# A change to a kernel

A Trainium2 kernel in raw Bass. Each change is traced through the code before it is run; then its result is given, and at the end why.

## The inputs

From the reference program:

~~~python
kernel_name = 'mk_xattn_ffn_d2_seqx_r8_66b887'
~~~

The reference program's inputs, by name, type and shape:

~~~text
x: float32 [4, 256, 512]
ctx_4096: float32 [4, 1601, 512]
L0_xattn_Wq: float32 [512, 512]
L0_xattn_bq: float32 [512]
L0_xattn_Wk: float32 [512, 512]
L0_xattn_bk: float32 [512]
L0_ffn_w_up: float32 [2048, 512]
L0_ffn_w_down: float32 [512, 2048]
L1_xattn_Wq: float32 [512, 4096]
L1_xattn_Wk: float32 [512, 512]
L1_xattn_Wv: float32 [512, 512]
L1_xattn_Wo: float32 [4096, 512]
L1_ffn_base_W: float32 [512, 512]
L1_ffn_gate_W: float32 [28, 512]
L1_ffn_lora_A: float32 [28, 8, 512]
L1_ffn_lora_B: float32 [28, 512, 8]
~~~

## The kernel

This version passes the check below. Parts that the changes do not touch are left out, as marked.

~~~python
import concourse.bass as bass
from concourse import mybir
from contextlib import ExitStack
import math
fp32 = mybir.dt.float32
fp16 = mybir.dt.float16
bf16 = mybir.dt.bfloat16
u32 = mybir.dt.uint32
ALU = mybir.AluOpType
ACT = mybir.ActivationFunctionType
AX = mybir.AxisListType
NB = 4
NTOK = 256
QT = NTOK // 128
NT = NB * QT
D = 512
DC = D // 128
# ... lines 18 to 23 stand in the diff
CTX_SLOTS = 12
KVH = 4
GRP = 8
HD = 128
NK = NTOK + NC
KT1 = -(-NK // 128)
NCP = NC + NC % 2
NKP = NTOK + NCP
NE, RANK, TOPK_SCALE = 28, 8, 2.0
NR = NE * RANK
EPS = 1e-5
MAGIC = 1.5 * 2.0 ** 23
SX = 64.0
SW = 1024.0
SQ = 512.0
SP_ = 4096.0
def banks(n):
    return [(o, min(512, n - o)) for o in range(0, n, 512)]
CUT0 = banks(NC)
CUT_TILES = [range(4 * j, min(4 * j + 4, KT0)) for j in range(len(CUT0))]
def mm3(nc, out, a, b, start, stop):
    nc.tensor.matmul(out, a[0], b[0], start=start, stop=False)
    nc.tensor.matmul(out, a[0], b[1], start=False, stop=False)
    return nc.tensor.matmul(out, a[1], b[0], start=False, stop=stop)
class Chain:
    def __init__(self, eng, sem, base=0):
        self.eng, self.sem, self.base, self.n = eng, sem, base, 0
    def __call__(self, ins):
        self.n += 1
        ins.then_inc(self.sem, 1)
        self.eng.wait_ge(self.sem, self.base + self.n)
def row_moments(nc, K, n):
    return nc.vector.bn_stats(K["st"][:, bass.ds(n, 1), :].rearrange("p a c -> p (a c)"),
                              K["x"][:, bass.ds(n, 1), :].rearrange("p a d -> p (a d)"))
def layer_norm_var(nc, chain, K, stats, s_var, moments):
    mv, ve, yh = stats
    for n in moments:
        last = row_moments(nc, K, n)
    if moments:
        chain(last)
    for n in range(NT):
        last = nc.vector.bn_aggr(mv[:, n, :], K["st"][:, n, :])
# ... lines 66 to 98 left out
def build(nc, x, ctx4, Wq0, bq0, Wk0, bk0, Wup, Wdn, Wq1, Wk1, Wv1, Wo1, baseW, gateW, loraA, loraB, out):
    k_scr = nc.dram_tensor("k_scr", (NB, KVH, 128, 2 * NCP), fp16, kind="Internal").ap()
    v_scr = nc.dram_tensor("v_scr", (NB, KVH, 128, KT0 * 2 * HD), fp16, kind="Internal").ap()
    wq_scr = nc.dram_tensor("wq_scr", (KVH, 8, 128, 2 * 512), fp16, kind="Internal").ap()
    wo_scr = nc.dram_tensor("wo_scr", (KVH, 8, 128, 2 * 512), fp16, kind="Internal").ap()
    with ExitStack() as keep:
        def sbk(name, shape, dt):
            return keep.enter_context(nc.sbuf_tensor(name, shape, dt))
        ps = keep.enter_context(nc.psum_tensor("ps", [128, 8, 512], fp32))
# ... lines 108 to 117 left out
        with ExitStack() as a:
            M = {
                "m": a.enter_context(nc.sbuf_tensor("m_split", [128, 2, DC, 512], fp16)),
                "qb": a.enter_context(nc.sbuf_tensor("q_bias", [128, DC], fp32)),
                "wb": a.enter_context(nc.sbuf_tensor("wb_split", [128, 2, DC], fp16)),
                "c0": a.enter_context(nc.sbuf_tensor("c0", [128, 1], fp32)),
                "ctx": a.enter_context(nc.sbuf_tensor("ctx_raw", [128, CTX_SLOTS, D], fp32)),
                "prob": a.enter_context(nc.sbuf_tensor("prob0", [128, NC], fp32)),
                "upT": a.enter_context(nc.sbuf_tensor("up_T", [128, FC, DC, 128], bf16)),
                "tot": a.enter_context(nc.sbuf_tensor("tot", [128, 2, 6], fp32)),
                "ones": a.enter_context(nc.sbuf_tensor("ones", [128, 1], fp32)),
                "nat": a.enter_context(nc.sbuf_tensor("ctx_nat", [128, 2, KT0, D], fp16)),
                "ctT": a.enter_context(nc.sbuf_tensor("ctx_T", [128, 2, KT0, DC, 128], fp16)),
                "loaded": [a.enter_context(nc.semaphore(f"ctx_loaded{j}")) for j in range(len(CUT0))],
                "turned": [a.enter_context(nc.semaphore(f"ctx_turned{j}")) for j in range(len(CUT0))],
                "vst": a.enter_context(nc.sbuf_tensor("v_stage", [128, 2, KVH, 4, 2, HD], fp16)),
                "xq": a.enter_context(nc.sbuf_tensor("xq", [128, QT, D], bf16)),
                "xqT": a.enter_context(nc.sbuf_tensor("xqT", [128, QT, DC, 128], bf16)),
                "x_turned": [a.enter_context(nc.semaphore(f"token_turned{i}")) for i in range(2)],
                "sx": a.enter_context(nc.sbuf_tensor("sxf", [128, QT, 3], fp32)),
                "unit": a.enter_context(nc.sbuf_tensor("unit", [128, QT], fp32)),
                "f_stats": stats_tiles(lambda name, shape, dt: a.enter_context(nc.sbuf_tensor(name, shape, dt)), "f"),
                "f_var": a.enter_context(nc.semaphore("token_var")),
                "f_pow": a.enter_context(nc.semaphore("token_pow")),
                "f_chain": a.enter_context(nc.semaphore("token_chain")),
                "xq_ready": a.enter_context(nc.semaphore("token_ready")),
                "unit_ready": a.enter_context(nc.semaphore("token_unit")),
                "wv_loaded": a.enter_context(nc.semaphore("wv_loaded")),
                "xln_ready": a.enter_context(nc.semaphore("xln_ready")),
                "nat_hi": a.enter_context(nc.semaphore("nat_hi")),
                "nat_lo": a.enter_context(nc.semaphore("nat_lo")),
                "stats": stats_tiles(lambda name, shape, dt: a.enter_context(nc.sbuf_tensor(name, shape, dt)), "0"),
            }
            M["wv_raw"] = M["vst"][:, 0].rearrange("p h t s n -> p (h t s n)").bitcast(fp32).rearrange("p (c n) -> p c n", c=DC)
# ... lines 152 to 154 left out
            attention0(nc, ps, K, M, ctx4, Wq1, Wo1, Wup, Wdn, k_scr, v_scr, wq_scr, wo_scr)
            ffn0(nc, ps, K, M)
        attention1(nc, ps, K, k_scr, v_scr, wq_scr, wo_scr)
        ffn1(nc, ps, K, baseW, gateW, loraA, loraB, out)
def context_rows(kt):
    return 128 if kt < KT0 - 1 else REST
def load_context(sp, M, ctx4, b, j):
    t0, t1 = CUT_TILES[j][0], CUT_TILES[j][-1] + 1
    if j < len(CUT_TILES) - 1:
        sp.dma_start(M["ctx"][:, t0 % CTX_SLOTS:t0 % CTX_SLOTS + 4, :],
                     ctx4[b:b + 1, t0 * 128:t1 * 128, :].rearrange("a (t p) d -> p (a t) d", p=128)
                     ).then_inc(M["loaded"][j], 16)
    else:
        sp.dma_start(M["ctx"][0:REST, t0 % CTX_SLOTS, :],
                     ctx4[b:b + 1, t0 * 128:NC, :].rearrange("a p d -> p (a d)")
                     ).then_inc(M["loaded"][j], 16)
def load_context_rest(sp, M, ctx4, b):
    sp.wait_ge(M["nat_lo"], b * KT0 + CUT_TILES[0][-1] + 1)
    load_context(sp, M, ctx4, b, 3)
def turn_context(sp, M, b, j):
    t0, t1 = CUT_TILES[j][0], CUT_TILES[j][-1] + 1
    for s, ready in enumerate((M["nat_hi"], M["nat_lo"])):
        sp.wait_ge(ready, b * KT0 + t1)
        sp.dma_start_transpose(M["ctT"][:, s, t0:t1].rearrange("p t c n -> p (t c) n"),
                               M["nat"][:, s, t0:t1, :].rearrange("p t d -> p (t d)")).then_inc(M["turned"][j], 16)
def context_cut(M, s, j, i):
    if j == len(CUT0) - 1:
        return M["ctT"][:, s, KT0 - 1, i, 0:REST]
# ... lines 183 to 198 left out
def prepare(nc, ps, K, M, x, ctx4, Wq0, bq0, Wk0, bk0, Wk1, Wv1):
    with ExitStack() as c:
        def sb(name, shape, dt):
            return c.enter_context(nc.sbuf_tensor(name, shape, dt))
        def sem(name):
            return c.enter_context(nc.semaphore(name))
# ... lines 205 to 208 left out
        s_w = [sem(f"p_w{i}") for i in range(3)]
        s_var, s_pow, s_ch = sem("p_var"), sem("p_pow"), sem("p_ch")
        s_b, s_xin, s_id, s_hi, s_lo, s_m, s_mh, s_ml, s_col, s_wb = (
            sem(n) for n in ("p_b", "p_x", "p_id", "p_hi", "p_lo", "p_m", "p_mh", "p_ml", "p_col", "p_wb"))
# ... lines 213 to 224 left out
        def _(pool):
            nc.gpsimd.memset(M["nat"][64:128, :, KT0 - 1, :], 0.0).then_inc(s_id, 1)
# ... lines 227 to 299 left out
        def _(pe):
            pe.wait_ge(s_lo, 2)
            for i in range(DC):
                for d in range(DC):
                    last = mm3(nc, ps[:, i, :], [spl[:, 0, h, d, i * 128:(i + 1) * 128] for h in range(2)],
# ... lines 305 to 316 left out
def attention0(nc, ps, K, M, ctx4, Wq1, Wo1, Wup, Wdn, k_scr, v_scr, wq_scr, wo_scr):
    with ExitStack() as c:
        def sb(name, shape, dt):
            return c.enter_context(nc.sbuf_tensor(name, shape, dt))
        def sem(name):
            return c.enter_context(nc.semaphore("a_" + name))
# ... lines 323 to 325 left out
        pT = sb("probT0", [128, 2, KT0, 128], fp16)
        kst = sb("k_stage", [128, 2, 2, NCP], fp16)
        vst = M["vst"]
# ... lines 329 to 339 left out
        NG = -(-KT0 // 4)
# ... lines 341 to 346 left out
        p_order += [("v", kt) for kt in range(KT0)]
# ... lines 348 to 352 left out
        VPARTS = [(0, 4), (4, 8), (8, KT0 - 1), (KT0 - 1, KT0)]
        NP = 16
        CH = 3 * QT + 3 * QT
        f_loaded = [sem(f"f_loaded{i}") for i in range(2)]
        f_half, f_used, f_total, f_totalled = sem("f_half"), sem("f_used"), sem("f_total"), sem("f_totalled")
        f_turned = [sem(f"f_turned{i}") for i in range(2)]
        t_ready, t_hi, t_free = sem("t_ready"), sem("t_hi"), [sem(f"t_free{i}") for i in range(2)]
        p_ready, p_hi, p_free = sem("p_ready"), sem("p_hi"), [sem(f"p_free{i}") for i in range(2)]
        chain_s = sem("chain")
        q_hi, q_lo = sem("q_hi"), sem("q_lo")
        s_ready, s_free, bias_ready = sem("s_ready"), sem("s_free"), sem("bias_ready")
        k_staged, v_staged = sem("k_staged"), sem("v_staged")
        k_stored, v_stored = ([sem(f"{n}_stored{i}") for i in range(2)] for n in "kv")
        wv_hi, wv_lo = sem("wv_hi"), sem("wv_lo")
        w_hi, w_scaled, w_lo, padded = sem("w_hi"), sem("w_scaled"), sem("w_lo"), sem("padded")
        w_loaded, w_stored = [sem(f"w_loaded{i}") for i in range(2)], [sem(f"w_stored{i}") for i in range(2)]
# ... lines 369 to 374 left out
        def cut_out(bank, j):
            return bank[:, 0:REST] if j == len(CUT0) - 1 else bank.rearrange("p (t n) -> p t n", n=128)
# ... lines 377 to 390 left out
        def _(sp):
# ... lines 392 to 407 left out
                sp.dma_start_transpose(dst, tern[:, n % 2]).then_inc(f_turned[n % 2], 16)
            def ffn_weights(b, n):
                if b >= 2:
                    turn_piece(b, n)
                if n + 2 < NFP:
                    ffn_piece(b, n + 2)
            def key_store(b, h):
                sp.wait_ge(k_staged, b * KVH + h + 1)
                sp.dma_start(k_scr[b, h], kst[:, h % 2].rearrange("p s n -> p (s n)")).then_inc(k_stored[h % 2], 16)
            def batch(b):
                if b == 0:
                    for n in (2, 3):
                        turn_context(sp, M, 0, n)
                ffn_piece(b, 0)
                ffn_piece(b, 1)
                if b < NB - 1:
                    sp.wait_ge(M["nat_lo"], (b + 1) * KT0)
                    for j in range(3):
                        load_context(sp, M, ctx4, b + 1, j)
                ffn_weights(b, 0)
                ffn_weights(b, 1)
                key_store(b, 0)
                key_store(b, 1)
                ffn_weights(b, 2)
                key_store(b, 2)
                ffn_weights(b, 3)
                ffn_weights(b, 4)
                key_store(b, 3)
                ffn_weights(b, 5)
                ffn_weights(b, 6)
                ffn_weights(b, 7)
                for j in range(len(CUT_TILES)):
                    if j < 2:
                        value_stores(b, j)
                    if b < NB - 1:
                        if j == 0:
                            load_context_rest(sp, M, ctx4, b + 1)
                        sp.wait_ge(p_ready, p_at(b, "v", CUT_TILES[j][-1]))
                        turn_context(sp, M, b + 1, j)
                if b == NB - 1:
                    for n in range(2):
                        sp.wait_ge(M["xq_ready"], n + 1)
# ... lines 450 to 466 stand in the diff
        def _(pool):
            nc.gpsimd.memset(kst[:, :, :, NC - 1:NCP], 0.0).then_inc(padded, 1)
            def load_piece(n):
                if n >= 2:
                    pool.wait_ge(w_lo, n - 1)
                pool.dma_start(wraw[:, n % 2, :], piece(n)[0]).then_inc(w_loaded[n % 2], 16)
            load_piece(0)
            load_piece(1)
            for n in range(NB * NP):
                s = n % 2
                pool.wait_ge(w_loaded[s], 16 * (n // 2 + 1))
                if n >= 2:
                    pool.wait_ge(w_stored[s], 16 * (n // 2))
                nc.gpsimd.tensor_scalar(wspl[:, s, 0, :], wraw[:, s, :], SW, None, ALU.mult).then_inc(w_hi, 1)
                pool.wait_ge(w_hi, n + 1)
                nc.gpsimd.tensor_scalar(wraw[:, s, :], wraw[:, s, :], SW, None, ALU.mult).then_inc(w_scaled, 1)
                pool.wait_ge(w_scaled, n + 1)
                nc.gpsimd.tensor_tensor(wspl[:, s, 1, :], wraw[:, s, :], wspl[:, s, 0, :], ALU.subtract).then_inc(w_lo, 1)
                if n + 2 < NB * NP:
                    load_piece(n + 2)
                pool.wait_ge(w_lo, n + 1)
                pool.dma_start(piece(n)[1], wspl[:, s].rearrange("p s n -> p (s n)")).then_inc(w_stored[s], 16)
            pool.wait_ge(M["f_var"], 1)
            nc.gpsimd.tensor_tensor(M["f_stats"][2][:, 0, :], M["f_stats"][1][:, :], K["mhalf"][:, :],
                                    ALU.pow).then_inc(M["f_pow"], 1)
        @block.scalar
# ... lines 493 to 500 stand in the diff
                    act.wait_ge(bias_ready, b * QT + q + 1)
                for j in some:
                    o, w = CUT0[j]
                    nc.scalar.activation(prob[:, o:o + w], ps[:, j, 0:w], ACT.Exp, bias=mx[:, q, 6:7],
                                         scale=1.0 / (SQ * SX), accum_out=rs[:, q, j:j + 1]).then_inc(s_free, 1)
            def keys_hi(b, h, some=range(4)):
                if some[0] == 0:
                    act.wait_ge(k_stored[h % 2], 16 * (2 * b + h // 2 + 1))
                for j in some:
                    o, w = CUT0[j]
                    act.wait_ge(p_ready, p_at(b, "k", h, j))
                    nc.scalar.activation(kst[:, h % 2, 0, o:o + w], pbank(pj["k", h, j])[:, 0:w], ACT.Copy,
                                         scale=1.0 / SW).then_inc(p_hi, 1)
            def probs_hi(b, q, groups=range(NG)):
                for g in groups:
                    t = min(4, KT0 - 4 * g)
                    r = rows(4 * g)
                    act.wait_ge(t_ready, t_at(b, "p", q, g))
                    nc.scalar.activation(pT[0:r, 0, 4 * g:4 * g + t, :],
                                         tbank(tj["p", q, g])[0:r, 0:t * 128].rearrange("p (t n) -> p t n", t=t),
                                         ACT.Copy, scale=SP_).then_inc(t_hi, 1)
            def query(b, i):
                n = pj["q", i]
                act.wait_ge(p_ready, p_at(b, "q", i))
                nc.scalar.activation(q32[:, i, :], pbank(n)[:, 0:NTOK], ACT.Identity, bias=M["qb"][:, i:i + 1],
                                     scale=SQ / math.sqrt(D) / (SX * SW)).then_inc(p_free[n % 2], 1)
            def query_hi(b, i):
                n = pj["q", i]
                act.wait_ge(p_free[n % 2], b * (PJ // 2) + n // 2 + 2)
                nc.scalar.activation(qT[:, 0, i, :], q32[:, i, :], ACT.Copy).then_inc(q_hi, 1)
            def batch(b, more):
                keys_hi(b, 0, (0,))
                keys_hi(b, 1, (0,))
                for q in range(QT):
                    act.wait_ge(t_ready, t_at(b, "ln", q))
                    nc.scalar.activation(xT[:, 0, :, q * 128:(q + 1) * 128],
                                         tbank(tj["ln", q]).rearrange("p (c n) -> p c n", c=DC), ACT.Copy,
                                         scale=SX).then_inc(t_hi, 1)
                keys_hi(b, 0, (1,))
                keys_hi(b, 1, (1,))
                for i in range(DC):
                    query(b, i)
                    query_hi(b, i)
                    if i == 1:
                        keys_hi(b, 0, (2,))
                        keys_hi(b, 1, (2,))
                keys_hi(b, 0, (3,))
                keys_hi(b, 1, (3,))
                keys_hi(b, 2, (0,))
                exps(b, 0, (0, 1))
                keys_hi(b, 2, (1,))
                exps(b, 0, (2, 3))
                keys_hi(b, 2, (2, 3))
                for g in range(NG):
                    probs_hi(b, 0, (g,))
                keys_hi(b, 3, (0,))
                exps(b, 1, (0, 1))
                keys_hi(b, 3, (1,))
                exps(b, 1, (2, 3))
                keys_hi(b, 3, (2, 3))
                for g in range(NG):
# ... lines 562 to 568 stand in the diff
                                         ACT.Copy, scale=1.0 / SW).then_inc(p_hi, 1)
                    if more:
                        if kt % 4 == 0:
                            act.wait_ge(M["loaded"][kt // 4], b * 16 + 32)
                        natural_hi(nc, M, kt)
            act.wait_ge(M["wv_loaded"], 16)
            nc.scalar.activation(K["wv"][:, 0], M["wv_raw"][:, :, :], ACT.Copy, scale=SW).then_inc(wv_hi, 1)
            with act.Fori(0, NB - 1) as b:
                batch(b, True)
            batch(NB - 1, False)
        @block.vector
        def _(dve):
            def lo(dst, src, scale, hi, done):
                nc.vector.scalar_tensor_tensor(dst, src, scale, hi, ALU.mult, ALU.subtract).then_inc(done, 1)
            def maximum(b, q, j):
                dve.wait_ge(s_ready, 4 * (b * QT + q) + j + 1)
                return nc.vector.reduce_max(mx[:, q, j:j + 1], ps[:, j, 0:CUT0[j][1]], AX.X)
            def bias(b, q, h, chain):
                chain(maximum(b, q, 3))
                keys_lo(b, h, (0,))
                chain(nc.vector.reduce_max(mx[:, q, 4:5], mx[:, q, 0:4], AX.X))
                chain(nc.vector.tensor_scalar(mx[:, q, 5:6], mx[:, q, 4:5], cc[:, q:q + 1], None, ALU.add))
                nc.vector.tensor_scalar(mx[:, q, 6:7], mx[:, q, 5:6], cc[:, q:q + 1], -1.0 / (SQ * SX),
                                        ALU.subtract, ALU.mult).then_inc(bias_ready, 1)
            def keys_lo(b, h, some=range(4)):
                for j in some:
                    o, w = CUT0[j]
                    n = pj["k", h, j]
                    dve.wait_ge(p_hi, p_hi_at(b, "k", h, j))
                    lo(kst[:, h % 2, 1, o:o + w], pbank(n)[:, 0:w], 1.0 / SW, kst[:, h % 2, 0, o:o + w], p_free[n % 2])
                if j == 3:
                    dve.wait_ge(p_free[n % 2], b * (PJ // 2) + n // 2 + 2)
                    dve.sem_inc(k_staged, 1)
            def probs_lo(b, q, groups=range(NG)):
                for g in groups:
                    t = min(4, KT0 - 4 * g)
                    n, r = tj["p", q, g], rows(4 * g)
                    dve.wait_ge(t_hi, t_hi_at(b, "p", q, g))
                    lo(pT[0:r, 1, 4 * g:4 * g + t, :].rearrange("p t n -> p (t n)"), tbank(n)[0:r, 0:t * 128], SP_,
                       pT[0:r, 0, 4 * g:4 * g + t, :].rearrange("p t n -> p (t n)"), t_free[n % 2])
            def magnitudes(b, n):
                dve.wait_ge(f_loaded[n % 2], b * (NFP // 2 * 16) + n // 2 * 16 + 16)
# ... lines 611 to 657 left out
            def batch(b, more, ffn, sums=False):
# ... lines 659 to 713 left out
                for kt in range(KT0):
                    n, r = pj["v", kt], rows(kt)
                    dve.wait_ge(p_hi, p_hi_at(b, "v", kt))
                    v = vst[0:r, kt // 4 % 2, :, kt % 4]
                    lo(v[:, :, 0, :], pbank(n)[0:r, :].rearrange("p (h n) -> p h n", h=KVH), 1.0 / SW,
                       v[:, :, 1, :], p_free[n % 2])
                    if more:
                        dve.wait_ge(M["nat_hi"], b * KT0 + KT0 + kt + 1)
                        natural_lo(nc, M, kt)
                    if kt in [t1 for _, t1 in VPARTS]:
                        m = pj["v", kt - 1]
                        dve.wait_ge(p_free[m % 2], b * (PJ // 2) + m // 2 + 2)
                        dve.sem_inc(v_staged, 1)
# ... lines 727 to 736 left out
                n = pj["v", KT0 - 1]
                dve.wait_ge(p_free[n % 2], b * (PJ // 2) + n // 2 + 2)
                dve.sem_inc(v_staged, 1)
# ... lines 740 to 746 left out
            batch(NB - 1, False, ternary)
        @block.tensor
        def _(pe):
            for s in t_free + p_free:
                pe.sem_inc(s, 1)
            pe.sem_inc(s_free, 4)
# ... lines 753 to 759 left out
            def scores(b, q, some=range(4)):
                for j in some:
                    o, w = CUT0[j]
                    pe.wait_ge(s_free, 4 * (b * QT + q) + j + 1)
                    for i in range(DC):
                        last = mm3(nc, cut_out(ps[:, j, :], j), [qT[:, s, i, q * 128:(q + 1) * 128] for s in range(2)],
                                   [context_cut(M, s, j, i) for s in range(2)], i == 0, i == DC - 1)
                    last.then_inc(s_ready, 1)
            def keys(b, h, some=range(4)):
                for j in some:
                    o, w = CUT0[j]
                    if h == 0:
                        pe.wait_ge(M["turned"][j], (b + 1) * 32)
                    out = p_take(b, "k", h, j)
                    for i in range(DC):
                        last = mm3(nc, cut_out(out, j), [K["wk"][:, s, i, h * 128:(h + 1) * 128] for s in range(2)],
                                   [context_cut(M, s, j, i) for s in range(2)], i == 0, i == DC - 1)
                    last.then_inc(p_ready, 1)
            def turn(b, q, groups):
                for g in groups:
# ... lines 780 to 782 left out
                    for kt in range(4 * g, min(4 * g + 4, KT0)):
# ... lines 784 to 791 left out
            def attend(b, q, tiles, out):
                for kt in tiles:
                    r = rows(kt)
                    last = mm3(nc, out, [pT[0:r, s, kt, :] for s in range(2)], [nat[0:r, s, kt, :] for s in range(2)],
                               kt == 0, kt == KT0 - 1)
                if tiles[-1] == KT0 - 1:
                    last.then_inc(p_ready, 1)
            def query(b, i):
                out = p_take(b, "q", i)
                for j in range(DC):
                    last = mm3(nc, out[:, 0:NTOK], [M["m"][:, s, j, i * 128:(i + 1) * 128] for s in range(2)],
                               [xT[:, s, j, :] for s in range(2)], j == 0, j == DC - 1)
                last.then_inc(p_ready, 1)
            def batch(b, sums=False):
# ... lines 806 to 826 left out
                for q in range(QT):
                    for j in range(DC):
                        last = mm3(nc, out[:, q:q + 1], [xT[:, s, j, q * 128:(q + 1) * 128] for s in range(2)],
# ... lines 830 to 851 left out
                attend(b, 1, range(KT0), out)
                pe.wait_ge(wv_lo, 1)
                for kt in range(KT0):
                    r = rows(kt)
                    out = p_take(b, "v", kt)
                    for i in range(DC):
                        last = mm3(nc, out[0:r, :], [ctT[:, s, kt, i, 0:r] for s in range(2)],
# ... lines 859 to 863 left out
            batch(NB - 1)
def ffn0(nc, ps, K, M):
    R = 3
    HALF = FC // 2
    with ExitStack() as c:
        def sb(name, shape, dt):
            return c.enter_context(nc.sbuf_tensor(name, shape, dt))
        def sem(name):
            return c.enter_context(nc.semaphore("f_" + name))
# ... lines 873 to 878 left out
        chain_s, const, up_ready, relu_done, scale_ready, scaled, hb_ready, dn_ready, dn_done = (
            sem(n) for n in ("chain", "const", "up_ready", "relu_done", "scale_ready", "scaled", "hb_ready",
                             "dn_ready", "dn_done"))
        h_turned = [[sem(f"h_turned{i}{k}") for k in range(2)] for i in range(2)]
# ... lines 883 to 988 left out
def attention1(nc, ps, K, k_scr, v_scr, wq_scr, wo_scr):
    NKA = KT1 * 128
    LAST = NK - (KT1 - 1) * 128
    CUT1 = banks(NK)
    HALF = [(0, 1024), (1024, NK - 1024)]
    NU = KVH * NB
    PV0 = 8
    LEAD = 4
    OB, QB, WB = 4, 5, 6
    with ExitStack() as c:
        def sb(name, shape, dt):
            return c.enter_context(nc.sbuf_tensor(name, shape, dt))
        def sem(name):
            return c.enter_context(nc.semaphore("c_" + name))
        xT = sb("xT1", [128, 2, DC, NB * NTOK], fp16)
        wq = sb("wq_s", [128, DC, 2, 2, 512], fp16)
        wo = sb("wo_s", [128, GRP, 2, 512], fp16)
        kb = sb("keys", [128, 2, 2, NKP], fp16)
        vb = sb("values", [128, 2, KT1, 2 * HD], fp16)
        wq_loaded, wo_loaded = sem("wq_loaded"), sem("wo_loaded")
        k_loaded, v_loaded = [sem(f"k_loaded{e}") for e in range(2)], [sem(f"v_loaded{e}") for e in range(2)]
        def load_wq(sp, kv):
            sp.dma_start(wq[:, :, :, :, :].rearrange("p i c s n -> p (i c) (s n)"),
                         wq_scr[bass.ds(kv, 1)].rearrange("a i p n -> p (a i) n")).then_inc(wq_loaded, 16)
        def load_wo(sp, kv):
            sp.dma_start(wo[:, :, :, :].rearrange("p i s n -> p i (s n)"),
                         wo_scr[bass.ds(kv, 1)].rearrange("a i p n -> p (a i) n")).then_inc(wo_loaded, 16)
        def load_keys(sp, kv, b):
            sp.dma_start(kb[:, b % 2, :, NTOK:NKP],
                         k_scr[b, bass.ds(kv, 1)].rearrange("h p (s n) -> p (h s) n", s=2)
                         ).then_inc(k_loaded[b % 2], 16)
        def load_values(sp, kv, b):
            sp.dma_start(vb[:, b % 2, QT:KT1, :], v_scr[b, bass.ds(kv, 1)].rearrange(
                "h p (t n) -> p (h t) n", t=KT0)).then_inc(v_loaded[b % 2], 16)
        def first_loads(sp):
            load_wq(sp, 0)
            load_keys(sp, 0, 0)
            load_values(sp, 0, 0)
            load_wo(sp, 0)
        layer_norm_turned(nc, ps, K, xT, SX, "c", (), first_loads)
        qT = sb("qT1", [128, 2, 2, NTOK], fp16)
        sc = sb("weights32", [128, QT, NK], fp32)
        hl = sb("weights16", [128, QT, 2, NKA], fp16)
        pT = sb("weightsT", [128, 2, 2 * KT1, NTOK], fp16)
# ... lines 1033 to 1040 stand in the diff
        pv_done, ot_hi, ot_lo, wo_ready, wo_taken, consts, chain_s = (
            sem(n) for n in ("pv_done", "ot_hi", "ot_lo", "wo_ready", "wo_taken", "consts", "chain"))
        block = c.enter_context(nc.Block())
        small = ps[:, QB, 0:NTOK]
        turned = ps[:, OB, 0:NTOK]
        def scores_half(f):
            return ps[:, 2 * f:2 * f + 2, :].rearrange("p b n -> p (b n)")[:, 0:HALF[f][1]]
        def units(first, rest, eng):
            first()
            with eng.Fori(0, NU // 2 - 1) as i:
                for e in range(2):
                    rest(i * 2 + e, e, True)
            rest(NU - 2, 0, True)
            rest(NU - 1, 1, False)
        @block.sync
        def _(sp):
# ... lines 1057 to 1064 stand in the diff
            def unit(kv, b, following):
                u = kv * NB + b
                for h in range(GRP):
                    for q in range(QT):
                        turn(u, h, q)
                        if (h, q) == (1, 1) and b == 0 and kv:
                            sp.wait_ge(wo_ready, u * QT)
                            load_wo(sp, kv)
                        if following is None:
                            continue
                        if (h, q) == (0, 0):
                            sp.wait_ge(s_ready, u * (GRP * QT * 2) + 1)
                            load_keys(sp, *following)
                        if (h, q) == (2, 0):
                            sp.wait_ge(pv_done, u * GRP + 2)
                            load_values(sp, *following)
                        if (h, q) == (5, 0) and b == NB - 1:
                            sp.wait_ge(q_ready, (u + 1) * GRP)
                            load_wq(sp, kv + 1)
            for u in range(NU):
                kv, b = u // NB, u % NB
                following = ((u + 1) // NB, (u + 1) % NB) if u + 1 < NU else None
                unit(kv, b, following)
# ... lines 1088 to 1093 stand in the diff
                act.wait_ge(q_ready, G + 1)
                nc.scalar.activation(qT[:, h % 2, 0, :], small, ACT.Copy,
                                     scale=SQ / math.sqrt(HD) / (SX * SW)).then_inc(q_hi, 1)
            def latent_keys(u, e):
                act.wait_ge(l_ready, 2 * u + 1)
                nc.scalar.activation(kb[:, e, 0, 0:NTOK], small, ACT.Copy, scale=1.0 / SW).then_inc(l_hi, 1)
            def latent_values(u, e):
                act.wait_ge(l_ready, 2 * u + 2)
                nc.scalar.activation(vb[:, e, 0:QT, HD:2 * HD], small.rearrange("p (t n) -> p t n", t=QT), ACT.Copy,
                                     scale=1.0 / SW).then_inc(l_hi, 1)
            def exps(G, q):
                act.wait_ge(nb_ready, G * QT + q + 1)
                act.wait_ge(lo_done, G * QT + q + 1)
                for f, (o, w) in enumerate(HALF):
                    nc.scalar.activation(sc[:, q, o:o + w], scores_half(f), ACT.Exp, bias=mx[:, q, 2:3],
                                         scale=1.0 / (SQ * SX), accum_out=rs[:, q, f:f + 1]).then_inc(e_done, 1)
            def weights_hi(G, q):
                act.wait_ge(r_ready, G * QT + q + 1)
                act.wait_ge(t_done[q], (G + 1) * 32)
                nc.scalar.activation(hl[:, q, 0, 0:NK], sc[:, q, :], ACT.Copy, scale=rs[:, q, 3:4]).then_inc(h_done, 1)
            def turned_out(G, h):
                act.wait_ge(pv_done, G + 3)
                nc.scalar.activation(oT[:, h % 2, 0, :], turned, ACT.Copy, scale=1.0 / SP_).then_inc(ot_hi, 1)
            def step(u, e, h, lags, more):
                G = u * GRP + h
                exps(G, 0)
                if h < GRP - 1 or more:
                    query(G + 1, h + 1)
                weights_hi(G, 0)
                exps(G, 1)
                if lags >= 2:
                    turned_out(G - 2, h)
                if h == GRP - 3 and more:
                    latent_keys(u + 1, 1 - e)
                if h == GRP - 2 and more:
                    latent_values(u + 1, 1 - e)
                weights_hi(G, 1)
            def first():
                act.wait_ge(consts, 1)
                latent_keys(0, 0)
                latent_values(0, 0)
                query(0, 0)
# ... lines 1136 to 1143 left out
            G = NU * GRP
# ... lines 1145 to 1147 left out
        def _(dve):
# ... lines 1149 to 1151 left out
            def query(G, h):
                low(qT[:, h % 2, 1, :], small, SQ / math.sqrt(HD) / (SX * SW), qT[:, h % 2, 0, :], q_hi, G + 1, q_lo)
            def latent_keys(u, e):
                low(kb[:, e, 1, 0:NTOK], small, 1.0 / SW, kb[:, e, 0, 0:NTOK], l_hi, 2 * u + 1, l_lo)
            def latent_values(u, e):
                low(vb[:, e, 0:QT, 0:HD], small.rearrange("p (t n) -> p t n", t=QT), 1.0 / SW, vb[:, e, 0:QT, HD:2 * HD],
                    l_hi, 2 * u + 2, l_lo)
            def turned_out(G, h):
                low(oT[:, h % 2, 1, :], turned, 1.0 / SP_, oT[:, h % 2, 0, :], ot_hi, G + 1, ot_lo)
            def maxima(G, q, chain):
                for f in range(2):
                    dve.wait_ge(s_ready, (G * QT + q) * 2 + f + 1)
                    last = nc.vector.reduce_max(mx[:, q, f:f + 1], scores_half(f), AX.X)
                chain(last)
                nc.vector.tensor_scalar(mx[:, q, 2:3], mx[:, q, 0:1], mx[:, q, 1:2], -1.0 / (SQ * SX), ALU.max,
                                        ALU.mult).then_inc(nb_ready, 1)
            def row_sum(G, q, chain):
                dve.wait_ge(e_done, (G * QT + q) * 2 + 4)
                chain(nc.vector.tensor_scalar(rs[:, q, 2:3], rs[:, q, 0:1], rs[:, q, 1:2], 1.0 / SP_, ALU.add, ALU.mult))
                nc.vector.reciprocal(rs[:, q, 3:4], rs[:, q, 2:3]).then_inc(r_ready, 1)
            def weights_lo(t, q):
                low(hl[:, q, 1, 0:NK], sc[:, q, :], rs[:, q, 3:4], hl[:, q, 0, 0:NK], h_done, t + 1, lo_done)
            def output(u, q):
                dve.wait_ge(wo_ready, u * QT + q + 1)
                xs = K["x"][:, bass.ds(u % NB * QT + q, 1), :].rearrange("p a d -> p (a d)")
# ... lines 1177 to 1212 left out
            G = NU * GRP
# ... lines 1214 to 1216 left out
            for q in range(QT):
                output(NU - 1, q)
        @block.tensor
        def _(pe):
            pe.sem_inc(e_done, 2)
            pe.sem_inc(lo_done, 2)
            pe.sem_inc(pv_done, 2)
            pe.sem_inc(ot_lo, 1)
            pe.sem_inc(wo_taken, QT)
            for s in t_done:
                pe.sem_inc(s, 32)
            def tokens(u):
                return [xT[:, s, :, bass.ds(u % NB * NTOK, NTOK)] for s in range(2)]
            def latent_keys(u):
                kv, tok = u // NB, tokens(u)
                for i in range(DC):
                    last = mm3(nc, small, [K["wk"][:, s, i, bass.ds(kv * HD, HD)] for s in range(2)],
                               [tok[s][:, i, :] for s in range(2)], i == 0, i == DC - 1)
                last.then_inc(l_ready, 1)
            def latent_values(u):
                kv = u // NB
                for q in range(QT):
                    for i in range(DC):
                        last = mm3(nc, small[:, q * 128:(q + 1) * 128],
                                   [xT[:, s, i, bass.ds(u % NB * NTOK + q * 128, 128)] for s in range(2)],
                                   [K["wv"][:, s, i, bass.ds(kv * HD, HD)] for s in range(2)], i == 0, i == DC - 1)
                last.then_inc(l_ready, 1)
            def query(u, h):
                tok = tokens(u)
                if h == 0:
                    pe.wait_ge(wq_loaded, (u // NB + 1) * 16)
                for i in range(DC):
                    last = mm3(nc, small, [wq[:, i, h // 4, s, h % 4 * HD:(h % 4 + 1) * HD] for s in range(2)],
                               [tok[s][:, i, :] for s in range(2)], i == 0, i == DC - 1)
                last.then_inc(q_ready, 1)
            def scores(u, e, h, q):
                for f in range(2):
                    pe.wait_ge(e_done, ((u * GRP + h) * QT + q) * 2 + f + 1)
                    for j in (2 * f, 2 * f + 1):
                        o, w = CUT1[j]
                        last = mm3(nc, ps[:, j, 0:w], [qT[:, h % 2, s, q * 128:(q + 1) * 128] for s in range(2)],
                                   [kb[:, e, s, o:o + w] for s in range(2)], True, True)
                    last.then_inc(s_ready, 1)
            def attend(G, e, h, tiles):
                for kt in tiles:
                    if kt == 0:
# ... lines 1263 to 1273 stand in the diff
                    pe.wait_ge(wo_loaded, (u // NB + 1) * 16)
                for q in range(QT):
                    if h == 0:
                        pe.wait_ge(wo_taken, u * QT + q + 1)
                    last = mm3(nc, ps[:, WB + q, :], [oT[:, h % 2, s, q * 128:(q + 1) * 128] for s in range(2)],
                               [wo[:, h, s, :] for s in range(2)], h == 0, h == GRP - 1)
                    if h == GRP - 1:
                        last.then_inc(wo_ready, 1)
            def step(u, e, h, lags, more):
                G = u * GRP + h
                pe.wait_ge(q_lo, G + 1)
                if h == 0:
                    pe.wait_ge(l_lo, 2 * u + 1)
                    pe.wait_ge(k_loaded[e], (u // 2 + 1) * 16)
                scores(u, e, h, 0)
                if h < GRP - 1 or more:
                    if h == GRP - 2 and more:
                        pe.wait_ge(l_lo, 2 * u + 3)
                    if h == GRP - 1:
                        pe.wait_ge(l_lo, 2 * u + 4)
                    query(u if h < GRP - 1 else u + 1, (h + 1) % GRP)
                behind = e if h >= 2 else 1 - e
                if lags >= 2:
                    if h == 2:
                        pe.wait_ge(l_lo, 2 * u + 2)
                        pe.wait_ge(v_loaded[e], (u // 2 + 1) * 16)
                    attend(G - 2, behind, (h - 2) % GRP, range(PV0))
                scores(u, e, h, 1)
                if lags >= 2:
                    attend(G - 2, behind, (h - 2) % GRP, range(PV0, KT1))
                if h in (GRP - 3, GRP - 2) and more:
                    pe.wait_ge(q_lo, G + 2)
                    if h == GRP - 3:
                        latent_keys(u + 1)
                    else:
                        latent_values(u + 1)
                if lags >= 3:
                    project(u if h >= 3 else u - 1, (h - 3) % GRP)
            def first():
                pe.wait_ge(consts, 1)
                latent_keys(0)
                pe.wait_ge(l_lo, 1)
# ... lines 1316 to 1326 left out
            G = NU * GRP
            project(NU - 1, GRP - 3)
            for n in (2, 1):
                attend(G - n, 1, GRP - n, range(KT1))
                project(NU - 1, GRP - n)
def layer_norm_turned(nc, ps, K, xT, scale, tag, moments, loads):
    with ExitStack() as c:
        def sb(name, shape, dt):
            return c.enter_context(nc.sbuf_tensor(name + tag, shape, dt))
        def sem(name):
            return c.enter_context(nc.semaphore(tag + "n_" + name))
# ... lines 1338 to 1340 left out
        var_ready, pow_ready, chain_s, xln_ready, t_ready, t_hi, t_lo = (
            sem(n) for n in ("var_ready", "pow_ready", "chain", "xln_ready", "t_ready", "t_hi", "t_lo"))
# ... lines 1343 to 1383 left out
def ffn1(nc, ps, K, baseW, gateW, loraA, loraB, out):
    GA = NE + NR
    HR = NR // 2
    with ExitStack() as c:
        def sb(name, shape, dt):
            return c.enter_context(nc.sbuf_tensor(name, shape, dt))
        def sem(name):
            return c.enter_context(nc.semaphore("d_" + name))
        xT = sb("xT2", [128, 2, DC, NB * NTOK], fp16)
# ... lines 1393 to 1408 left out
        loaded = [sem(f"loaded{i}") for i in range(4)]
# ... lines 1410 to 1418 left out
        (iota_s, w_ready, w_hi, w_lo, ga_ready, ga_free, top_s, ex_ready, hg_ready, ht_ready, ht_hi, ht_lo,
         y_ready, y_free, chain_s) = (sem(n) for n in (
             "iota", "w_ready", "w_hi", "w_lo", "ga_ready", "ga_free", "top", "ex_ready", "hg_ready",
             "ht_ready", "ht_hi", "ht_lo", "y_ready", "y_free", "chain"))
        stored = [sem(f"stored{i}") for i in range(2)]
# ... lines 1424 to 1443 left out
        def _(pe):
# ... lines 1445 to 1470 left out
            def gates(n):
                if n >= 2:
                    pe.wait_ge(ga_free, n - 1)
                for i in range(DC):
                    last = mm3(nc, ps[:, 4 + n % 2, 0:GA], [xT[:, s, i, n * 128:(n + 1) * 128] for s in range(2)],
                               [gaT[:, s, i, :] for s in range(2)], i == 0, i == DC - 1)
                last.then_inc(ga_ready, 1)
            def base(n):
                if n >= 2:
                    pe.wait_ge(y_free, n - 1)
                for i in range(DC):
                    mm3(nc, ps[:, 6 + n % 2, :], [xT[:, s, i, n * 128:(n + 1) * 128] for s in range(2)],
# ... lines 1483 to 1486 left out
            for n in range(NT):
# ... lines 1488 to 1497 left out
                for r in range(2):
                    last = mm3(nc, ps[:, 6 + n % 2, :], [hgT[:, n % 2, s, r, :] for s in range(2)],
# ... lines 1500 to 1584 left out
~~~

## The check

Each version is built for the chip and then run in the instruction-level simulator with its race detector on. The run must end, and the outputs must be finite and agree with the reference within bounds. A version can fail by a data race, a semaphore race, a deadlock, NaN or inf, wrong values, a read of memory that it has not written, or a refusal by the build. The simulator fills memory that was never written with NaN and refuses most reads of bytes that still belong to an earlier tile.

## Change 1, to the kernel above

~~~diff
--- before.py
+++ after.py
@@ -18,6 +18,8 @@
 NC = 1601
 KT0 = -(-NC // 128)
 REST = NC - (KT0 - 1) * 128
+DUP = 128 - REST
+V_STORES = (32, 80)
 F = 2048
 FC = F // 128
 NFP = F * D // (128 * 1024)
@@ -450,17 +452,27 @@
                         turn_token(sp, M, n)
                 for k in (2, 3):
                     value_stores(b, k)
+            def last_values(b):
+                to = v_scr[b].rearrange("h p (t s n) -> p h t s n", t=KT0, s=2)[:, :, KT0 - 1]
+                v = vst[:, 1, :, 0]
+                for s in range(2):
+                    sp.dma_start(to[0:REST, :, s, :], v[0:REST, :, 1, :]).then_inc(v_stored[1], 16)
+                sp.dma_start(to[REST:128, :, 1, :], v[0:DUP, :, 0, :]).then_inc(v_stored[1], 16)
+                sp.dma_start(to[REST:128, :, 0, :], v[REST - DUP:REST, :, 0, :]).then_inc(v_stored[1], 16)
             def value_stores(b, k):
                 t0, t1 = VPARTS[k]
                 sp.wait_ge(v_staged, b * len(VPARTS) + k + 1)
+                if t1 == KT0:
+                    last_values(b)
+                    return
                 sp.dma_start(v_scr[b].rearrange("h p n -> p h n")[:, :, t0 * 2 * HD:t1 * 2 * HD],
                              vst[:, k % 2, :, 0:t1 - t0].rearrange("p h t s n -> p h (t s n)")).then_inc(v_stored[k % 2], 16)
             for b in range(NB):
                 batch(b)
             for s in k_stored:
                 sp.wait_ge(s, 16 * (2 * NB + 1))
-            for s in v_stored:
-                sp.wait_ge(s, 32 * (NB + 1))
+            for n, s in zip(V_STORES, v_stored):
+                sp.wait_ge(s, n * (NB + 1))
             for s in w_stored:
                 sp.wait_ge(s, 16 * (NP // 2 * NB))
         @block.gpsimd
@@ -493,8 +505,8 @@
         def _(act):
             for s in k_stored:
                 act.sem_inc(s, 16)
-            for s in v_stored:
-                act.sem_inc(s, 32)
+            for n, s in zip(V_STORES, v_stored):
+                act.sem_inc(s, n)
             act.wait_ge(padded, 1)
             def exps(b, q, some):
                 if some[0] == 0:
@@ -562,7 +574,7 @@
                     probs_hi(b, 1, (g,))
                 for kt in range(KT0):
                     if kt % 4 == 0:
-                        act.wait_ge(v_stored[kt // 4 % 2], 32 * (b + 1) + kt // 8 * 16)
+                        act.wait_ge(v_stored[kt // 4 % 2], V_STORES[kt // 4 % 2] * (b + 1) + kt // 8 * 16)
                     act.wait_ge(p_ready, p_at(b, "v", kt))
                     nc.scalar.activation(vst[0:rows(kt), kt // 4 % 2, :, kt % 4, 1, :],
                                          pbank(pj["v", kt])[0:rows(kt), :].rearrange("p (h n) -> p h n", h=KVH),
@@ -1033,8 +1045,8 @@
         mx = sb("row_max", [128, QT, 3], fp32)
         rs = sb("row_sum", [128, QT, 4], fp32)
         oT = sb("oT", [128, 2, 2, NTOK], fp16)
-        s_ready, nb_ready, e_done, r_ready, h_done, lo_done = (
-            sem(n) for n in ("s_ready", "nb_ready", "e_done", "r_ready", "h_done", "lo_done"))
+        s_ready, nb_ready, e_done, r_ready, h_done, lo_done, hi_packed, lo_packed = (
+            sem(n) for n in ("s_ready", "nb_ready", "e_done", "r_ready", "h_done", "lo_done", "hi_packed", "lo_packed"))
         t_done = [sem(f"t_done{q}") for q in range(QT)]
         q_ready, q_hi, q_lo, l_ready, l_hi, l_lo = (
             sem(n) for n in ("q_ready", "q_hi", "q_lo", "l_ready", "l_hi", "l_lo"))
@@ -1057,8 +1069,9 @@
             def turn(u, h, q):
                 G = u * GRP + h
                 sp.wait_ge(pv_done, G + 1)
-                sp.wait_ge(h_done, G * QT + q + 1)
+                sp.wait_ge(hi_packed, G * QT + q + 1)
                 sp.dma_start_transpose(pT[:, h % 2, 0:KT1, q * 128:(q + 1) * 128], hl[:, q, 0, :]).then_inc(t_done[q], 16)
+                sp.wait_ge(lo_packed, G * QT + q + 1)
                 sp.wait_ge(lo_done, G * QT + q + 3)
                 sp.dma_start_transpose(pT[:, h % 2, KT1:2 * KT1, q * 128:(q + 1) * 128], hl[:, q, 1, :]
                                        ).then_inc(t_done[q], 16)
@@ -1088,6 +1101,12 @@
         @block.gpsimd
         def _(pool):
             nc.gpsimd.memset(hl[:, :, :, NK:NKA], 0.0).then_inc(consts, 1)
+            pool.wait_ge(consts, 1)
+            for t in range(NU * GRP * QT):
+                q = t % QT
+                pool.wait_ge(h_done, t + 1)
+                nc.gpsimd.tensor_copy(hl[:, q, 0, NK:NKA], hl[:, q, 0, NK - LAST:NK - LAST + DUP]).then_inc(hi_packed, 1)
+                nc.gpsimd.tensor_copy(hl[:, q, 1, NKA - LAST + DUP:NKA], hl[:, q, 0, NK - LAST + DUP:NK]).then_inc(lo_packed, 1)
         @block.scalar
         def _(act):
             def query(G, h):
@@ -1263,11 +1282,13 @@
                         for q in range(QT):
                             pe.wait_ge(t_done[q], (G + 2) * 32)
                         pe.wait_ge(ot_lo, G + 1)
-                    r = 128 if kt < KT1 - 1 else LAST
-                    v = [vb[0:r, e, kt, HD:2 * HD], vb[0:r, e, kt, 0:HD]]
-                    last = mm3(nc, turned, v, [pT[0:r, h % 2, s * KT1 + kt, :] for s in range(2)], kt == 0, kt == KT1 - 1)
+                    if kt < KT1 - 1:
+                        v = [vb[:, e, kt, HD:2 * HD], vb[:, e, kt, 0:HD]]
+                        mm3(nc, turned, v, [pT[:, h % 2, s * KT1 + kt, :] for s in range(2)], kt == 0, False)
                 if kt == KT1 - 1:
-                    last.then_inc(pv_done, 1)
+                    nc.tensor.matmul(turned, vb[:, e, kt, HD:2 * HD], pT[:, h % 2, kt, :], start=False, stop=False)
+                    nc.tensor.matmul(turned, vb[:, e, kt, 0:HD], pT[:, h % 2, KT1 + kt, :], start=False,
+                                     stop=True).then_inc(pv_done, 1)
             def project(u, h):
                 pe.wait_ge(ot_lo, u * GRP + h + 2)
                 if h == 0:
~~~

### Trace

Step 1, the hunks in order.
- Constants: `DUP = 128 - REST`, `V_STORES = (32, 80)`.
- SP, attention0: `last_values(b)` replaces the single store of `VPARTS[3]` with four DMAs from `vst` to `v_scr` on `v_stored[1]`. The end waits use 32 and 80.
- ACT, attention0: the seeds of `v_stored` become 32 and 80.
- ACT, value loop: the wait on `v_stored` uses the same pair.
- attention1: new semaphores `hi_packed`, `lo_packed`.
- SP `turn`: the hi transpose waits for `hi_packed`; the lo transpose also waits for `lo_packed`.
- Pool: 256 trips of two `tensor_copy` inside `hl`.
- PE `attend`: the last tile takes two full-height matmuls instead of three on `LAST` rows.

Step 2, the numbers. NC = 1601, KT0 = 13, REST = 1601 - 1536 = 65, DUP = 63. NK = 1857, KT1 = 15, LAST = 1857 - 1792 = 65, NKA = 1920. REST equals LAST, because NTOK = 256 is two whole tiles.

Step 3, shapes in `last_values`. `vst` is [128, 2, KVH, 4, 2, HD]. `v = vst[:, 1, :, 0]` is [128, 4, 2, 128]. Tile 12 is written at `kt // 4 % 2` = 1 and `kt % 4` = 0, so the slot is right. `to` is [p, h, s, n] at t = 12.
- The first two DMAs put `v[0:65, :, 1, :]`, the hi part, into rows 0..64 of both s.
- The third puts `v[0:63, :, 0, :]`, lo of tokens 0..62, into rows 65..127 of s = 1.
- The fourth puts `v[2:65, :, 0, :]`, lo of tokens 2..64, into rows 65..127 of s = 0.

Each pair has equal shapes, [65, 4, 128] or [63, 4, 128]. The four destinations are disjoint and together cover all 128 rows. Partitions stay in dim 0 of the SBUF side. Only rows 0..64 are read, and ACT and DVE both wrote these for `rows(kt)`.

Step 4, do the products come out right? The weight side, tile 14, columns 1792..1919:
- hi: 1792..1856 are tokens 0..64. The first copy writes 1857:1920 from 1792:1855, which is hi of tokens 0..62, 63 columns each.
- lo: 1792..1856 are lo of tokens 0..64. The second copy writes `NKA - LAST + DUP` = 1918 to 1920 from hi 1855:1857, tokens 63 and 64. Columns 1857..1917 keep the memset's zero.

First matmul, s = 1 with hi weights: rows 0..64 give v_hi·w_hi; rows 65..127 give v_lo·w_hi for tokens 0..62. Second, s = 0 with lo weights: rows 0..64 give v_hi·w_lo; rows 65..125 give finite v_lo times zero. Rows 126 and 127 have offsets 61 and 62 in the fourth DMA, hence tokens 63 and 64, and give v_lo·w_hi. All three products of 65 tokens occur exactly once.

Step 5, the counts on `v_stored`. Slot 0 per batch: k = 0 and 2, 32. Slot 1: k = 1 gives 16, k = 3 gives 64, total 80. ACT at kt = 4 waits for 80(b+1): at b = 0 the seed 80 meets it; at b = 1, 160 needs all five DMAs of batch 0; at b = 3, 320. At kt = 12 the wait is 80(b+1) + 16, so 96 at b = 0 needs the k = 1 store. The last wait of SP is 80·5 = 400 = seed + 4·80, and 32·5 = 160 on slot 0.

Could another DMA's partial increments meet these waits early? The DMA page of the Trainium skill warns that DMAs in flight on one semaphore can fill each other's counts. At kt = 12 the four DMAs of that batch are not issued yet: they wait `v_staged` for tile 12, which ACT has still to write. At kt = 4 the k = 1 store of that batch is likewise held back. Each wait equals the whole total that can have been issued, so no partial sum meets it.

Step 6, the reads by `last_values` against writers. SP waits `v_staged >= 4b + 4`. DVE raises that after `p_free` of tile 12, and its own lo write followed `p_hi`. The next write of slot 1 is behind the wait for 80(b+2). Loads of `v_scr` come in attention1, after SP's final wait.

Step 7, Pool's trips in attention1. `consts` rises at the memset and Pool waits for 1 itself before copying. Trip t = 0: `h_done >= 1`, q = 0; t = 1: q = 1; t = 255: `h_done >= 256`, q = 1. ACT's `weights_hi` raises `h_done` in the order (G,0), (G,1), so t = 2G + q matches.

Is the old content still being transposed when Pool overwrites it? ACT waits `t_done[q] >= (G+1)*32` before its write, with a seed of 32, so both transposes of G - 1 have landed; Pool follows that through `h_done`. This covers 1857:1920 in hi and 1918:1920 in lo.

Step 8, does ACT overwrite 1792:1857 while Pool still reads? ACT at G + 1 waits for both transposes of G. SP issued the hi one after `hi_packed >= t+1` and the lo one after `lo_packed >= t+1`, so both copies have completed. DVE meanwhile reads hi 0:1857 and writes lo 0:1857; Pool writes only 1857 and above. The GPSIMD page warns that Pool instructions do not order its cores against one another. The second copy reads 1855:1857, not written by the first, and each copy stays in its own partitions, so nothing depends on that order.

Step 9, a cycle? Pool waits only on `h_done`; ACT needs `t_done`, from transposes of the previous G, whose Pool trip came earlier. SP issues hi before the wait for `lo_packed`, which needs no transpose. Removing SP's wait on `h_done` loses nothing, since `hi_packed` t+1 follows `h_done` t+1.

Step 10, PE. In the loop `kt < KT1 - 1` runs mm3 with stop False, start at kt = 0. After `range(8)` kt ends at 7 and no tail runs; after `range(8, 15)` or `range(15)` kt ends at 14 and the two matmuls run, the second with stop and `pv_done`. Operands are [128, 128] and [128, 256] fp16 from partition 0, and the output stays in `turned`. `vb[:, e, 14]` is filled on all 128 partitions by `load_values`, behind `v_loaded[e]`. `pT` row 65..127 of tile 14 comes from the transposes over 1920 columns, behind `t_done`. Reuse of `pT` waits `pv_done`, raised by the last reader.

Step 11, legality. Pool touches only SBUF, fp16 to fp16 at 2-byte-aligned columns. Two more semaphores are small growth. No SBUF tensor is added.

Step 12, weighing. No fault was found. The riskiest new access is Pool's write of the `hl` tails, which lies between two generations of transposes; it is closed behind by `act.wait_ge(t_done[q], (G + 1) * 32)` with `h_done`, and ahead by `sp.wait_ge(hi_packed, G * QT + q + 1)` and its lo twin. The packed sum is complete term by term. The forecast is that the version should pass; what remains is a builder limit not visible here.

Verdict before the run: it passes the check (chance of passing: 91 in 100).

### Result

The version passed the check. It also gave the right result on a Trainium2 chip.

## Why change 1 passed

A near version produced NaN or inf:

~~~text
NonfiniteError: v_scr has 7808 nan elements, 1.8329326923076923%
~~~

From that version to this one:

~~~diff
--- before.py
+++ after.py
@@ -459,5 +459,5 @@
                     sp.dma_start(to[0:REST, :, s, :], v[0:REST, :, 1, :]).then_inc(v_stored[1], 16)
                 sp.dma_start(to[REST:128, :, 1, :], v[0:DUP, :, 0, :]).then_inc(v_stored[1], 16)
-                sp.dma_start(to[REST:2 * REST - DUP, :, 0, :], v[DUP:REST, :, 0, :]).then_inc(v_stored[1], 16)
+                sp.dma_start(to[REST:128, :, 0, :], v[REST - DUP:REST, :, 0, :]).then_inc(v_stored[1], 16)
             def value_stores(b, k):
                 t0, t1 = VPARTS[k]
@@ -1107,5 +1107,5 @@
                 pool.wait_ge(h_done, t + 1)
                 nc.gpsimd.tensor_copy(hl[:, q, 0, NK:NKA], hl[:, q, 0, NK - LAST:NK - LAST + DUP]).then_inc(hi_packed, 1)
-                nc.gpsimd.tensor_copy(hl[:, q, 1, NK:NK + LAST - DUP], hl[:, q, 0, NK - LAST + DUP:NK]).then_inc(lo_packed, 1)
+                nc.gpsimd.tensor_copy(hl[:, q, 1, NKA - LAST + DUP:NKA], hl[:, q, 0, NK - LAST + DUP:NK]).then_inc(lo_packed, 1)
         @block.scalar
         def _(act):
@@ -1287,7 +1287,6 @@
                         mm3(nc, turned, v, [pT[:, h % 2, s * KT1 + kt, :] for s in range(2)], kt == 0, False)
                 if kt == KT1 - 1:
-                    r = 2 * LAST - DUP
                     nc.tensor.matmul(turned, vb[:, e, kt, HD:2 * HD], pT[:, h % 2, kt, :], start=False, stop=False)
-                    nc.tensor.matmul(turned, vb[0:r, e, kt, 0:HD], pT[0:r, h % 2, KT1 + kt, :], start=False,
+                    nc.tensor.matmul(turned, vb[:, e, kt, 0:HD], pT[:, h % 2, KT1 + kt, :], start=False,
                                      stop=True).then_inc(pv_done, 1)
             def project(u, h):
~~~

The place most easily broken is the last tile of `v_scr`, because `load_values` reads all 128 rows of both halves while only 65 tokens exist. `last_values` covers them exactly: rows 0..64 of both halves take the hi part, rows 65..127 of `s = 1` take lo of tokens 0..62, and `to[REST:128, :, 0, :]` takes `v[REST - DUP:REST, ...]`, lo of tokens 2..64.

The near version ended that last store at `2 * REST - DUP` = 67. Rows 67..127 of `s = 0` stayed unwritten: 61 rows of 128 columns, 7808 elements. The printed share fits one `v_scr[b, h]` block: 128 · 13 · 256 = 425984. Its matmul read only 67 rows, so the fault is the load of unwritten memory, not a use in the sum. The check says that memory never written is filled with NaN, and the message shows the run refused over such elements of `v_scr`.

Filling the rows adds real but unwanted v_lo values, so the weights must cancel them. The lo columns 1857..1917 keep the memset's zero, and `hl[:, q, 1, NKA - LAST + DUP:NKA]` puts hi of tokens 63 and 64 in columns 1918 and 1919, opposite rows 126 and 127. Waits on `t_done`, `hi_packed` and `lo_packed` order the tails. The chip run also came out right.

The trace in hindsight. The forecast was right. Step 3 decided it: the four destinations "are disjoint and together cover all 128 rows", which is what the near version lacked. Step 4 then showed that the extra rows meet zero weights and that tokens 63 and 64 meet rows 126 and 127. Recounted, 80, 96, 160, 320 and 400 on `v_stored[1]` and the 256 Pool trips hold. The last step ranked the `hl` tails as riskiest; the near run points to row coverage in `v_scr`, which Step 3 had closed. The doubt about a builder limit is settled by the pass. Nothing decisive rested on left-out lines.

To carry over. When a partial last tile is packed with other data and consumers go full height, check that the stores cover every row the later load reads, and that each filler row meets a zero or its intended weight.
